# Decoder layer: blocked self-attention, cross-attention, mixture-of-experts feed-forward

A Trainium2 kernel in raw Bass, and a series of changes to it. Each change is traced through the code, then its result is given.

The kernel walks over groups of T = 4 sequences, and `walk` runs the attention steps of `STEPS` together with the 32 feed-forward chunks. The engine `pe` writes scores, values and projections into two alternating PSUM pairs and raises `pair_done`; `dve` and `act` read them and, with `pool`, prepare the next operands in SBUF. Each self-attention softmax takes a block maximum into `smax`, subtracts it into `S`, lets `act` take the exponential, and transposes the result into `Pt`. The row sums come out of the `av` matmuls as an extra column, and their reciprocals go to `rsum`, a view of the bytes of `smax`. Counting semaphores such as `s_ready`, `av_read` and `att_link` order all of this, including one `dve` instruction behind another.

## The inputs

The reference program's inputs, by name, type and shape:

~~~text
x: float32 [64, 128, 128]
ctx_768: float32 [64, 77, 96]
L0_attn_Wq: float32 [128, 128]
L0_attn_bq: float32 [128]
L0_attn_Wk: float32 [128, 128]
L0_attn_bk: float32 [128]
L0_attn_Wv: float32 [128, 128]
L0_attn_bv: float32 [128]
L0_attn_Wo: float32 [128, 128]
L0_attn_bo: float32 [128]
L0_xattn_Wq: float32 [128, 128]
L0_xattn_bq: float32 [128]
L0_xattn_Wk: float32 [96, 128]
L0_xattn_bk: float32 [128]
L0_xattn_Wv: float32 [96, 128]
L0_xattn_bv: float32 [128]
L0_ffn_w_router: float32 [128, 8]
L0_ffn_w_gating: float32 [128, 8]
L0_ffn_w_gate: float32 [8, 128, 512]
L0_ffn_w_up: float32 [8, 128, 512]
L0_ffn_w_down: float32 [8, 512, 128]
~~~

## The kernel

This version passes the check below. Parts that the changes do not touch are left out, as marked.

~~~python
from contextlib import ExitStack
import numpy as np
import concourse.bass as bass
from concourse import mybir
ALU = mybir.AluOpType
ACT = mybir.ActivationFunctionType
F32 = mybir.dt.float32
F32R = mybir.dt.float32r
BF16 = mybir.dt.bfloat16
AX = mybir.AxisListType.X
P = 128
HEADS, HD = 16, 8
CHUNK, DIL = 16, 3
QUAD = 4
NQ = HEADS // QUAD
BLK = 2 * CHUNK
PADT = 144
NLOC, NATR = 4, 5
NBLK = NLOC + NATR
T = 4
EPS = 1e-5
MASKED = -1e30
BANK = 512
SBLK = 8
VW = NLOC * HD + 1
C_ID = 0
C_HEADV = C_ID + P
C_HEADQ = C_HEADV + HEADS
C_KEEP = C_HEADQ + QUAD
C_MROW = C_KEEP
C_MCOL = C_MROW + P
C_SEL = C_MCOL + BANK
C_ALL = C_SEL + NBLK * P
def block_tokens(j):
    if j < NLOC:
        return [BLK * j + k for k in range(BLK)]
    if j < NLOC + DIL:
        return [(j - NLOC) + DIL * k for k in range(BLK)]
    r0 = j - NLOC - DIL
    return [DIL * (BLK + k % CHUNK) + r0 + k // CHUNK for k in range(BLK)]
def constants():
    c = np.zeros((P, C_ALL), np.float32)
    p = np.arange(P)
    c[:, C_ID:C_ID + P] = np.eye(P)
    c[:, C_HEADV:C_HEADV + HEADS] = (np.arange(HEADS)[None] % QUAD) == (p[:, None] // 32)
    c[:, C_HEADQ:C_HEADQ + QUAD] = np.arange(QUAD)[None] == (p[:, None] % 32) // HD
    half = (np.arange(P) % BLK) // CHUNK
    khalf = (np.arange(BANK) % BLK) // CHUNK
# ... lines 49 to 57 left out
JOBS = ["xt", "qk", "vn", "sc_last"] + [f"sc{b}" for b in range(T)] + ["vr0", "v5"]
# ... lines 59 to 62 left out
PAIR = {name: n % 2 for n, name in enumerate(JOBS)}
DONE_AT = {name: n // 2 + 1 for n, name in enumerate(JOBS)}
DONE_PER = len(JOBS) // 2
AV_PER = 3 * T
STEPS = [[[], [], []] for _ in range(32)]
# ... lines 68 to 84 left out
GATE_BANK, UP_BANK, XS_BANK = (0, 2, 2, 1), (1, 0, 0, 2), 1
DVE_ATT_LINKS = 34
DVE_FFN_LINKS = 3
def build_decoder(nc, x, ctx, cst, WqT, WkT, WvT, WoT, bq, bk, bv, bo, Wxq, Wxk, Wxv, bxq, bxk, bxv,
                  w_router, w_gating, w_gate, w_up, w_down, out):
    B, L, D = x.shape
    _, LC, DC = ctx.shape
    E, _, F = w_gate.shape
    G = B // T
    FC = F // P
    NCH = E * FC
    TOK = T * P
    SELF_SCALE = float(HD) ** -0.5
    CROSS_SCALE = float(D) ** -0.5
    PIECES = 3 * E
    assert L == P and D == P and F == 4 * P and NCH == 32 and G * T == B
    with ExitStack() as stack:
        def sb(name, shape, dt=F32):
            return stack.enter_context(nc.sbuf_tensor(name, shape, dt))
        def ps(name, shape):
            return stack.enter_context(nc.psum_tensor(name, shape, F32))
        def sem(name):
            return stack.enter_context(nc.semaphore(name))
# ... lines 108 to 112 left out
        ident = cs[:, C_ID:C_ID + P]
        headv = cs[:, C_HEADV:C_HEADV + HEADS]
        headq = cs[:, C_HEADQ:C_HEADQ + QUAD]
        wqT, wkT, wvT, woT, wxq = (sb(n, [P, P]) for n in ("wqT", "wkT", "wvT", "woT", "wxq"))
# ... lines 117 to 135 left out
        x2H, x2L = sb("x2H", [P, 512], F32R), sb("x2L", [P, 512], F32R)
        x2r = sb("x2r", [P, T, P])
        yo = sb("yo", [P, T, P])
        x_in = sb("x_in", [P, T, P])
        xb = sb("xb", [P, T, P])
        ctx_in = sb("ctx_in", [LC, T, DC])
        xT = sb("xT", [P, T, PADT])
        late = sb("late", [P, NQ * T * PADT])
        Kq = late[:, :].rearrange("p (g b t) -> p g b t", g=NQ, b=T)
        Pt = late[:, :].rearrange("p (s g j k) -> p s g j k", s=2, g=NQ, j=NBLK)
        Qr = sb("Qr", [P, T, NBLK, BLK])
        vH, vL = sb("vH", [P, TOK], F32R), sb("vL", [P, TOK], F32R)
        qo = sb("qo", [P, (2 * SBLK + T) * P])
        Qbd = qo[:, 0:2 * SBLK * P].rearrange("p (b j h k) -> p b j h k", b=2, j=SBLK, h=QUAD)
        Qbd_last = qo[:, 2 * SBLK * P:].rearrange("p (b h k) -> p b h k", b=T, h=QUAD)
        oL = qo[:, 0:TOK].rearrange("p (b c) -> p b c", b=T)
        oA = qo[:, TOK:2 * TOK].rearrange("p (b c) -> p b c", b=T)
        o5 = qo[:, 2 * TOK:3 * TOK].rearrange("p (b c) -> p b c", b=T)
        oT = qo[:, 3 * TOK:3 * TOK + T * PADT].rearrange("p (b t) -> p b t", b=T)
        big = sb("big", [P, T * NQ * NBLK * BLK])
        S = big[:, :].rearrange("p (b g j k) -> p b g j k", b=T, g=NQ, j=NBLK)
        Vbd = sb("Vbd", [P, 2, HEADS, VW])
        V5 = sb("V5", [P, T, HEADS, HD + 1])
        ctxT = sb("ctxT", [DC, T * LC])
        KxT = sb("KxT", [P, T, LC])
        at = 0
        views = []
        for width in (TOK, TOK, T * LC, TOK, TOK, TOK, TOK, TOK, TOK):
            views.append(big[:, at:at + width])
            at += width + width % 2
        assert at <= T * NQ * NBLK * BLK
        x1T, QxT = views[0], views[1].rearrange("p (b t) -> p b t", b=T)
        Px = views[2].rearrange("p (b k) -> p b k", b=T)
        PxT = views[3][0:LC, :].rearrange("p (b t) -> p b t", b=T)
        r1, r2, x1 = (views[n].rearrange("p (b d) -> p b d", b=T) for n in (4, 5, 6))
        x2T = views[7]
        Vx = views[8][0:LC, :].rearrange("p (b d) -> p b d", b=T)
        x2 = sb("x2", [P, T, P])
        cst_in = big[:, 0:C_ALL - C_KEEP]
        smax = sb("smax", [P, SBLK * NQ])
        rsum = smax[:, :].rearrange("p (s h) -> p s h", s=2)
        bst = sb("bst", [P, T, 6])
        pause = sb("pause", [P, 1])
        mv = sb("mv", [P, T, 2])
        vareps = sb("vareps", [P, T])
        rstd = sb("rstd", [P, T])
        bst3, mv3 = sb("bst3", [P, T, 6]), sb("mv3", [P, T, 2])
        vareps3, rstd3 = sb("vareps3", [P, T]), sb("rstd3", [P, T])
        xmax, xsum, xrec = sb("xmax", [P, T]), sb("xsum", [P, T]), sb("xrec", [P, T])
        lg = sb("lg", [P, 2 * T, E])
        lmax, lsum, lrec = (sb(n, [P, 2 * T]) for n in ("lmax", "lsum", "lrec"))
        cw = sb("cw", [P, T, E])
        csum, crec = sb("csum", [P, T]), sb("crec", [P, T])
        params_in = sem("params_in")
        piece_in = [sem(f"piece_in{n}") for n in range(4)]
        x_loaded, ctx_loaded, out_stored = sem("x_loaded"), sem("ctx_loaded"), sem("out_stored")
        dve_setup, pe_bias, bias_ready, act_setup = sem("dve_setup"), sem("pe_bias"), sem("bias_ready"), sem("act_setup")
        piece_hi, piece_lo = sem("piece_hi"), sem("piece_lo")
        pair_done = [sem("pair_done0"), sem("pair_done1")]
        xT_ready, q_ready, k_ready, xb_ready = sem("xT_ready"), sem("q_ready"), sem("k_ready"), sem("xb_ready")
        qbd_ready, qlast_ready, vH_ready, vL_ready = sem("qbd_ready"), sem("qlast_ready"), sem("vH_ready"), sem("vL_ready")
        ctxT_ready, kx_ready, vx_ready = sem("ctxT_ready"), sem("kx_ready"), sem("vx_ready")
        s_ready, p_ready, pt_ready = sem("s_ready"), sem("p_ready"), sem("pt_ready")
        v_ready, v5_ready, av_read = sem("v_ready"), sem("v5_ready"), sem("av_read")
        oTl_ready, oT_ready = sem("oTl_ready"), sem("oT_ready")
        var_ready, rstd_ready = sem("var_ready"), sem("rstd_ready")
        x1_ready, x1b_ready, x1T_ready, qx_ready = sem("x1_ready"), sem("x1b_ready"), sem("x1T_ready"), sem("qx_ready")
        sx_ready, ex_ready, pxT_ready = sem("sx_ready"), sem("ex_ready"), sem("pxT_ready")
        x2_ready, x2T_ready, lg_ready, elg_ready, cw_ready = (sem(n) for n in (
            "x2_ready", "x2T_ready", "lg_ready", "elg_ready", "cw_ready"))
        x2H_ready, x2L_ready, x2r_ready = sem("x2H_ready"), sem("x2L_ready"), sem("x2r_ready")
        xs_ready, xsT_done, xsH_ready, xsL_ready = sem("xs_ready"), sem("xsT_done"), sem("xsH_ready"), sem("xsL_ready")
        gate_done, up_done, down_done = sem("gate_done"), sem("up_done"), sem("down_done")
        silu_ready, h_ready, hH_ready, hL_ready = sem("silu_ready"), sem("h_ready"), sem("hH_ready"), sem("hL_ready")
        yT_ready, yt_done, r3_ready, var3_ready, rstd3_ready, out_ready = (sem(n) for n in (
            "yT_ready", "yt_done", "r3_ready", "var3_ready", "rstd3_ready", "out_ready"))
        att_link, ffn_link, setup_link = sem("att_link"), sem("ffn_link"), sem("setup_link")
        def done_at(name, g):
            return g * DONE_PER + DONE_AT[name]
        def walk(run_ffn, run_att):
            for n in range(NCH):
                for place in range(3):
                    if run_ffn:
                        run_ffn(n, place)
                    if run_att:
                        for name, *args in STEPS[n][place]:
                            run_att(name, args)
                if not run_ffn and n < PIECES:
                    run_att("piece", (n,))
        def tokens(view, j):
            if j < NLOC:
                return view[..., BLK * j:BLK * (j + 1)]
            v = view.rearrange("p b (i r) -> p b r i", r=DIL) if len(view.shape) == 3 else \
                view.rearrange("p (i r) -> p r i", r=DIL)
            if j < NLOC + DIL:
                return v[..., j - NLOC, 0:BLK]
            r = j - NLOC - DIL
            return v[..., r:r + 2, BLK:BLK + CHUNK]
# ... lines 234 to 242 left out
            def load(g, first=False):
                if not first:
                    sp.wait_ge(pair_done[PAIR["xt"]], done_at("xt", g - 1))
                    sp.wait_ge(xb_ready, 2 * (g - 1) + 1)
                sp.dma_start(x_in[:, :, :], x[bass.ds(g * T, T)].rearrange("b t d -> t b d")).then_inc(x_loaded, 16)
                sp.dma_start(ctx_in[:, :, :], ctx[bass.ds(g * T, T)].rearrange("b t d -> t b d")).then_inc(ctx_loaded, 16)
            def store(f):
                sp.wait_ge(out_ready, f + 1)
                sp.dma_start(out[bass.ds(f * T, T)].rearrange("b t d -> t b d"), yo[:, :, :]).then_inc(out_stored, 16)
# ... lines 252 to 268 left out
        def _(pe):
            nc_pe = nc.tensor
            pe.wait_ge(params_in, 16 * 18)
            pe.wait_ge(dve_setup, 1)
            nc_pe.matmul(xs_ps[:, 0:P], bv2[:, 0:1].broadcast_to([P, P]), woT[:, :], start=True, stop=False)
            nc_pe.matmul(xs_ps[:, 0:P], ones[:, :], rows[:, 0:P], start=False, stop=True)
            nc_pe.matmul(xs_ps[:, P:2 * P], ones[:, :], rows[:, P:2 * P], start=True, stop=True).then_inc(pe_bias, 1)
            pe.wait_ge(bias_ready, 1)
            def run_att(g, first=False):
                def scores(bank, operands):
                    nc_pe.matmul(bank, mrow[0:2, :], mcol[0:2, :], start=True, stop=False)
                    for n, (q, k) in enumerate(operands):
                        ins = nc_pe.matmul(bank[:, n * P:(n + 1) * P], q, k, start=False, stop=(n == len(operands) - 1))
                    return ins
                def transposes(t, src, n_out):
                    for b in range(T):
                        s = src[:, b, :]
                        k = s.shape[0]
                        ins = nc_pe.transpose(t[0:n_out, 0, b * k:(b + 1) * k], s, ident[0:k, 0:k])
                    return ins
                def step(name, args):
# ... lines 290 to 306 left out
                    elif name == "sc":
                        b, half = args
                        nm = f"sc{b}"
                        if half == 0:
                            pe.wait_ge(qbd_ready, T * g + b + 1)
                            if b == 0:
                                pe.wait_ge(vL_ready, g + 1)
                                pe.wait_ge(ctxT_ready, g + 1)
                            pe.wait_ge(s_ready, (T + 1) * g + b)
                        ins = scores(pair[PAIR[nm]][:, half, :],
                                     [(Qbd[:, b % 2, k], tokens(Kq[:, :, b, :], k))
# ... lines 318 to 333 left out
                    elif name == "vr":
# ... lines 335 to 337 left out
                        if b == 0:
                            pe.wait_ge(s_ready, (T + 1) * g + T)
                        else:
                            pe.wait_ge(av_read, AV_PER * g + 3 * b - 2)
                        t = pair[PAIR[f"vr{b}"]]
                        for k in range(2 * NLOC):
# ... lines 344 to 347 left out
                    elif name == "v5":
                        pe.wait_ge(s_ready, (T + 1) * g + T + 1)
                        t = pair[PAIR["v5"]]
                        nc_pe.matmul(t[:, 0, :], sel[:, NBLK - 1, :], vH[:, :], start=True, stop=False)
                        nc_pe.matmul(t[:, 0, :], sel[:, NBLK - 1, :], vL[:, :], start=False, stop=True).then_inc(pair_done[PAIR["v5"]], 1)
                    elif name == "av":
                        b, which = args
                        pe.wait_ge(pt_ready, T * g + b + 1)
                        pe.wait_ge(v_ready, T * g + b + 1)
                        if which == "A":
                            pe.wait_ge(v5_ready, g + 1)
                            pe.wait_ge(av_read, AV_PER * g + 3 * b)
                        t = pair[PAIR[f"av{b}{which}"]]
                        s = "LA".index(which)
                        for q in range(NQ):
                            ins = nc_pe.matmul(t[:, q // 2, (q % 2) * QUAD * VW:(q % 2 + 1) * QUAD * VW],
                                               Pt[:, b % 2, q, NLOC * s:NLOC * (s + 1), :],
                                               Vbd[:, s, QUAD * q:QUAD * (q + 1), :], start=True, stop=True)
                        ins.then_inc(pair_done[PAIR[f"av{b}{which}"]], 1)
                    elif name == "av5":
                        b, = args
                        pe.wait_ge(av_read, AV_PER * g + 3 * b + (2 if b + 1 < T else 1))
                        t = pair[PAIR[f"av{b}5"]]
                        w = QUAD * (HD + 1)
                        for q in range(NQ):
                            ins = nc_pe.matmul(t[0:BLK, 0, q * w:(q + 1) * w], Pt[:, b % 2, q, NBLK - 1, :],
                                               V5[:, b, QUAD * q:QUAD * (q + 1), :], start=True, stop=True)
                        ins.then_inc(pair_done[PAIR[f"av{b}5"]], 1)
                    elif name == "ot":
                        pe.wait_ge(av_read, AV_PER * g + AV_PER)
                        t = pair[PAIR["ot"]]
                        for s, o in enumerate((oL, oA)):
# ... lines 380 to 389 left out
                    elif name == "kv":
                        pe.wait_ge(ctxT_ready, g + 1)
                        pe.wait_ge(av_read, AV_PER * g + AV_PER - 1)
                        t = pair[PAIR["kv"]]
                        nc_pe.matmul(t[:, 0, 0:T * LC], wxk[:, :], ctxT[:, :], start=True, stop=True)
# ... lines 395 to 445 left out
            def scaled_tokens(f, e):
                pe.wait_ge(xs_ready, E * f + e + 1)
                for b in range(T):
                    ins = nc_pe.transpose(xs_ps[:, b * P:(b + 1) * P], xs[:, b, :], ident)
                ins.then_inc(xsT_done, 1)
            def three(dst, w, a, rh, rl, start, stop):
                nc_pe.matmul(dst, wH[(slice(None), *w)][:, a:a + P], rh, start=start, stop=False)
                nc_pe.matmul(dst, wH[(slice(None), *w)][:, a:a + P], rl, start=False, stop=False)
                return nc_pe.matmul(dst, wL[(slice(None), *w)][:, a:a + P], rh, start=False, stop=stop)
            def down(f, n):
                pe.wait_ge(hH_ready, NCH * f + n + 1)
                pe.wait_ge(hL_ready, NCH * f + n + 1)
                e, c = n // FC, n % FC
                three(y_ps[:, :], (2, e), c * P, hH[:, n % 2, :], hL[:, n % 2, :],
                      n == 0, n == NCH - 1).then_inc(down_done, 1)
            def transpose_y(f):
                pe.wait_ge(yT_ready, f + 1)
                for b in range(T):
                    ins = nc_pe.transpose(y_ps[:, b * P:(b + 1) * P], yo[:, b, :], ident)
                ins.then_inc(yt_done, 1)
# ... lines 466 to 519 left out
        def _(act):
# ... lines 521 to 529 left out
            def run_att(g, first=False):
                def step(name, args):
# ... lines 532 to 563 left out
                    elif name == "exps":
                        first_b, = args
                        for b in range(first_b, first_b + 2):
                            act.wait_ge(s_ready, (T + 1) * g + b + 2)
                            v = S[:, b].rearrange("p g j k -> p (g j k)")
                            sc.activation(v, v, ACT.Exp, scale=SELF_SCALE).then_inc(p_ready, 1)
# ... lines 570 to 612 left out
            def high(f, n, first=False):
                act.wait_ge(h_ready, NCH * f + n + 1)
                if n or not first:
                    act.wait_ge(down_done, NCH * f + n - 1)
                sc.copy(hH[:, n % 2, :], sh[:, n % 4, :]).then_inc(hH_ready, 1)
            def scaled_high(f, e, first=False):
                act.wait_ge(xsT_done, E * f + e + 1)
                if not first:
                    act.wait_ge(up_done, NCH * f + FC * (e - 1))
                sc.copy(xsH[:, e % 2, :], xs_ps[:, :]).then_inc(xsH_ready, 1)
            def tokens_high(g, first=False):
                act.wait_ge(x2T_ready, g + 1)
                if not first:
                    act.wait_ge(gate_done, NCH * g)
                sc.copy(x2H[:, :], x2T).then_inc(x2H_ready, 1)
            def take_y(f):
                act.wait_ge(down_done, NCH * f + NCH)
                act.wait_ge(out_stored, 16 * (f + 1))
                sc.copy(yo[:, :, :].rearrange("p b d -> p (b d)"), y_ps[:, :]).then_inc(yT_ready, 1)
# ... lines 632 to 672 left out
        def _(dve):
            ve = nc.vector
            links = [0, 0]
            def link(ins, s, base):
                which = 1 if s is ffn_link else 0
                links[which] += 1
                ins.then_inc(s, 1)
                dve.wait_ge(s, base + links[which])
            ve.memset(xT[:, :, P:PADT], 0.0)
            ve.memset(Qr[:, :, :, :], 0.0)
# ... lines 683 to 687 left out
            ve.tensor_copy(sel[:, :, :], cst_in[:, C_SEL - C_KEEP:].rearrange("p (j m) -> p j m", j=NBLK))
            ve.tensor_scalar(bv2[:, :], cols[:, 2:3], 2.0, None, ALU.mult)
            ve.tensor_scalar(bkq[:, :], headv[:, 0:NQ], cols[:, 1:2], None, ALU.mult)
            for s in range(2):
                ve.tensor_copy(Vbd[:, s, :, VW - 1], headv)
            ve.tensor_copy(V5[:, :, :, HD], headv.unsqueeze(1).broadcast_to([P, T, HEADS])).then_inc(dve_setup, 1)
            def stats(r, st, m, ve_out, do_link, base, s):
                for b in range(T):
                    ins = ve.bn_stats(st[:, b, :], r[:, b, :])
                do_link(ins, s, base)
                ve.memset(pause[:, :], 0.0)
                for b in range(T):
                    ins = ve.bn_aggr(m[:, b, :], st[:, b, :])
                do_link(ins, s, base)
                return ve.tensor_scalar(ve_out[:, :], m[:, :, 1], EPS, None, ALU.add)
            def normalise(dst, r, m, rs):
                for b in range(T):
                    ins = ve.tensor_scalar(dst[:, b, :], r[:, b, :], m[:, b, 0:1], rs[:, b:b + 1],
                                           ALU.subtract, ALU.mult)
                return ins
            def run_att(g, first=False):
                base = g * DVE_ATT_LINKS
                def lk(ins):
                    link(ins, att_link, base)
                def step(name, args):
                    if name == "qk":
                        dve.wait_ge(pair_done[PAIR["qk"]], done_at("qk", g))
                        if not first:
                            dve.wait_ge(pair_done[PAIR["av35"]], done_at("av35", g - 1))
                        for q in range(2):
                            ve.tensor_scalar(Kq[:, q, :, 0:P],
                                             pair[PAIR["qk"]][:, 1, :].rearrange("p (b t) -> p b t", b=T),
                                             headv[:, q:q + 1], bkq[:, q:q + 1], ALU.mult, ALU.add)
                    elif name == "k2":
                        for q in range(2, NQ):
                            ve.tensor_scalar(Kq[:, q, :, 0:P],
                                             pair[PAIR["qk"]][:, 1, :].rearrange("p (b t) -> p b t", b=T),
                                             headv[:, q:q + 1], bkq[:, q:q + 1], ALU.mult, ALU.add)
                        ve.tensor_copy(Kq[:, :, :, P:PADT],
                                       bkq[:, :].unsqueeze(2).unsqueeze(3).broadcast_to([P, NQ, T, PADT - P]))\
                            .then_inc(k_ready, 1)
                    elif name == "vn":
                        dve.wait_ge(vH_ready, g + 1)
                        ve.tensor_tensor(vL[:, :], pair[PAIR["vn"]][:, 0, :], vH[:, :].bitcast(F32), ALU.subtract)\
                            .then_inc(vL_ready, 1)
                    elif name == "sc" and args[1] == 1:
                        b, _ = args
                        nm = f"sc{b}"
                        dve.wait_ge(pair_done[PAIR[nm]], done_at(nm, g))
                        v = pair[PAIR[nm]][:, :, :].rearrange("p a (j q k) -> p (a j) q k", q=NQ, k=BLK)
                        m = smax[:, :].rearrange("p (j q) -> p j q", q=NQ)
                        dve.wait_ge(s_ready, (T + 1) * g + b + 1)
                        lk(ve.tensor_reduce(m, v, AX, ALU.max))
                        ve.tensor_tensor(S[:, b].rearrange("p q j k -> p j q k")[:, 0:SBLK], v,
                                         m.unsqueeze(3).broadcast_to([P, SBLK, NQ, BLK]), ALU.subtract)\
                            .then_inc(s_ready, 1)
                    elif name == "sc_last":
                        dve.wait_ge(pair_done[PAIR["sc_last"]], done_at("sc_last", g))
                        v = pair[PAIR["sc_last"]][:, 0, :].rearrange("p (b q k) -> p b q k", b=T, q=NQ)
                        m = smax[:, 0:T * NQ].rearrange("p (b q) -> p b q", b=T)
                        dve.wait_ge(av_read, AV_PER * g)
                        lk(ve.tensor_reduce(m, v, AX, ALU.max))
                        dve.wait_ge(x2L_ready, g)
                        ve.tensor_tensor(S[:, :, :, NBLK - 1, :], v, m.unsqueeze(3).broadcast_to([P, T, NQ, BLK]),
                                         ALU.subtract).then_inc(s_ready, 1)
                    elif name == "vr":
                        b, = args
                        nm = f"vr{b}"
                        dve.wait_ge(pair_done[PAIR[nm]], done_at(nm, g))
                        if b:
                            dve.wait_ge(pair_done[PAIR[f"av{b - 1}A"]], done_at(f"av{b - 1}A", g))
                        else:
                            if not first:
                                dve.wait_ge(pair_done[PAIR["av3A"]], done_at("av3A", g - 1))
                        hv = headv.unsqueeze(1).unsqueeze(3).broadcast_to([P, NLOC, HEADS, HD])
                        for s in range(2):
                            src = pair[PAIR[nm]][:, s, :].rearrange("p (k h d) -> p k h d", k=NLOC, h=HEADS)
                            dst = Vbd[:, s, :, 0:VW - 1].rearrange("p h (k d) -> p k h d", k=NLOC)
                            ins = ve.tensor_tensor(dst, src, hv, ALU.mult)
                        ins.then_inc(v_ready, 1)
                    elif name == "v5":
                        dve.wait_ge(pair_done[PAIR["v5"]], done_at("v5", g))
                        if not first:
                            dve.wait_ge(pair_done[PAIR["av35"]], done_at("av35", g - 1))
                        src = pair[PAIR["v5"]][:, 0, :].rearrange("p (b h d) -> p b h d", b=T, h=HEADS)
                        ve.tensor_tensor(V5[:, :, :, 0:HD], src,
                                         headv.unsqueeze(1).unsqueeze(3).broadcast_to([P, T, HEADS, HD]),
                                         ALU.mult).then_inc(v5_ready, 1)
                    elif name == "tr":
                        b, = args
                        dve.wait_ge(p_ready, T * g + b + 1)
                        if b == 0:
                            dve.wait_ge(pair_done[PAIR["sc3"]], done_at("sc3", g))
                        if b >= 2:
                            dve.wait_ge(pair_done[PAIR[f"av{b - 2}5"]], done_at(f"av{b - 2}5", g))
                        ve.transpose(Pt[:, b % 2].rearrange("p g j k -> p (g j k)"),
                                     S[:, b].rearrange("p g j k -> p (g j k)")).then_inc(pt_ready, 1)
                    elif name == "av":
                        b, which = args
                        nm = f"av{b}{which}"
                        dve.wait_ge(pair_done[PAIR[nm]], done_at(nm, g))
                        v = pair[PAIR[nm]][:, :, 0:2 * QUAD * VW].rearrange("p a (h c) -> p a h c", c=VW)
                        s = "LA".index(which)
                        rs = rsum[:, s, :].rearrange("p (a h) -> p a h", a=2)
                        if b == 0:
                            dve.wait_ge(s_ready, (T + 1) * g + T + 1)
                        dve.wait_ge(av_read, AV_PER * g + 3 * b)
                        lk(ve.reciprocal(rs, v[:, :, :, VW - 1]))
                        o = (oL if which == "L" else oA)[:, b, :].rearrange("p (a h d) -> p a h d", a=2, d=HD)
                        for k in range(NLOC):
                            q = slice(BLK * k, BLK * (k + 1))
                            ins = ve.tensor_tensor(o[q], v[q, :, :, HD * k:HD * (k + 1)],
                                                   rs[q].unsqueeze(3).broadcast_to([BLK, 2, HEADS // 2, HD]), ALU.mult)
                        ins.then_inc(av_read, 1)
                    elif name == "av5":
                        b, = args
                        nm = f"av{b}5"
                        dve.wait_ge(pair_done[PAIR[nm]], done_at(nm, g))
                        v = pair[PAIR[nm]][0:BLK, 0, 0:HEADS * (HD + 1)].rearrange("p (h c) -> p h c", c=HD + 1)
                        dve.wait_ge(av_read, AV_PER * g + 3 * b + 1)
                        lk(ve.reciprocal(rsum[0:BLK, 0, :], v[:, :, HD]))
                        ve.tensor_tensor(o5[0:BLK, b, :].rearrange("p (h d) -> p h d", d=HD), v[:, :, 0:HD],
                                         rsum[0:BLK, 0, :].unsqueeze(2).broadcast_to([BLK, HEADS, HD]), ALU.mult)\
                            .then_inc(av_read, 1)
                    elif name == "ot":
                        dve.wait_ge(oTl_ready, g + 1)
                        src = pair[PAIR["ot"]][:, 1, :].rearrange("p (b t) -> p b t", b=T)
                        dst = oT[:, :, :].rearrange("p b (i r) -> p b r i", r=DIL)
                        for r in range(DIL):
                            d = dst[:, :, r, 0:BLK]
                            ve.tensor_tensor(d, d, src[:, :, r * BLK:(r + 1) * BLK], ALU.add)
                        n_last = -(-(P - DIL * BLK - 1) // DIL)
                        for r in range(2):
                            d = dst[:, :, r, BLK:BLK + n_last]
                            ve.tensor_tensor(d, d, src[:, :, DIL * BLK + r * CHUNK:DIL * BLK + r * CHUNK + n_last],
                                             ALU.add)
                    elif name == "ot5":
                        dve.wait_ge(pair_done[PAIR["ot5"]], done_at("ot5", g))
                        src = pair[PAIR["ot5"]][:, 0, :].rearrange("p (b t) -> p b t", b=T)
                        n_last = (P - DIL * BLK - 2 + DIL - 1) // DIL
                        d = oT[:, :, :].rearrange("p b (i r) -> p b r i", r=DIL)[:, :, 2, BLK:BLK + n_last]
                        ve.tensor_tensor(d, d, src[:, :, CHUNK:CHUNK + n_last], ALU.add).then_inc(oT_ready, 1)
                    elif name == "wo":
                        dve.wait_ge(pair_done[PAIR["wo"]], done_at("wo", g))
                        dve.wait_ge(xb_ready, 2 * g + 1)
                        lk(ve.tensor_tensor(r1, pair[PAIR["wo"]][:, 0, :].rearrange("p (b d) -> p b d", b=T),
                                            xb[:, :, :], ALU.add))
                        stats(r1, bst, mv, vareps, link, base, att_link).then_inc(var_ready, 1)
                    elif name == "ln1":
                        dve.wait_ge(rstd_ready, 2 * g + 1)
                        normalise(x1, r1, mv, rstd).then_inc(x1_ready, 1)
                    elif name == "sx":
                        dve.wait_ge(pair_done[PAIR["sx"]], done_at("sx", g))
                        v = pair[PAIR["sx"]][:, 0, 0:T * LC].rearrange("p (b k) -> p b k", b=T)
                        lk(ve.tensor_reduce(xmax[:, :], v, AX, ALU.max))
                        ve.tensor_tensor(Px, v, xmax[:, :].unsqueeze(2).broadcast_to([P, T, LC]), ALU.subtract)\
                            .then_inc(sx_ready, 1)
                    elif name == "pt":
                        dve.wait_ge(ex_ready, g + 1)
                        lk(ve.tensor_reduce(xsum[:, :], Px, AX, ALU.add))
                        lk(ve.reciprocal(xrec[:, :], xsum[:, :]))
                    elif name == "ax":
                        dve.wait_ge(pair_done[PAIR["ax"]], done_at("ax", g))
                        dve.wait_ge(x1b_ready, g + 1)
                        for b in range(T):
                            ins = ve.scalar_tensor_tensor(r2[:, b, :], pair[PAIR["ax"]][:, 0, b * P:(b + 1) * P],
                                                          xrec[:, b:b + 1], xb[:, b, :], ALU.mult, ALU.add)
                        lk(ins)
                        stats(r2, bst, mv, vareps, link, base, att_link).then_inc(var_ready, 1)
                    elif name == "ln2":
# ... lines 858 to 863 left out
                    elif name == "rt":
                        dve.wait_ge(pair_done[PAIR["rt"]], done_at("rt", g))
                        v = pair[PAIR["rt"]][:, 0, 0:T * 2 * E].rearrange("p (s e) -> p s e", e=E)
                        lk(ve.tensor_reduce(lmax[:, :], v, AX, ALU.max))
                        ve.tensor_tensor(lg[:, :, :], v, lmax[:, :].unsqueeze(2).broadcast_to([P, 2 * T, E]),
                                         ALU.subtract).then_inc(lg_ready, 1)
                    elif name == "cw2":
                        dve.wait_ge(elg_ready, g + 1)
                        lk(ve.tensor_reduce(lsum[:, :], lg[:, :, :], AX, ALU.add))
                        lk(ve.reciprocal(lrec[:, :], lsum[:, :]))
                        lk(ve.tensor_tensor(lg[:, :, :], lg[:, :, :],
                                            lrec[:, :].unsqueeze(2).broadcast_to([P, 2 * T, E]), ALU.mult))
                        v = lg[:, :, :].rearrange("p (b s) e -> p b s e", s=2)
                        lk(ve.tensor_tensor(v[:, :, 0, :], v[:, :, 0, :], v[:, :, 1, :], ALU.mult))
                        lk(ve.tensor_reduce(csum[:, :], v[:, :, 0, :], AX, ALU.add))
                        lk(ve.tensor_scalar(csum[:, :], csum[:, :], 1e-9, None, ALU.add))
                        lk(ve.reciprocal(crec[:, :], csum[:, :]))
                        ve.tensor_tensor(cw[:, :, :], v[:, :, 0, :],
                                         crec[:, :].unsqueeze(2).broadcast_to([P, T, E]), ALU.mult).then_inc(cw_ready, 1)
                return step
            def scaled_low(f, e):
                dve.wait_ge(xsH_ready, E * f + e + 1)
                ve.tensor_tensor(xsL[:, e % 2, :], xs_ps[:, :], xsH[:, e % 2, :].bitcast(F32), ALU.subtract)\
                    .then_inc(xsL_ready, 1)
            def tokens_low(g):
                dve.wait_ge(x2H_ready, g + 1)
                ve.tensor_tensor(x2L[:, :], x2T, x2H[:, :].bitcast(F32), ALU.subtract).then_inc(x2L_ready, 1)
            def add_y(f):
                fb = f * DVE_FFN_LINKS
                links[1] = 0
                dve.wait_ge(yt_done, f + 1)
                dve.wait_ge(x2r_ready, f + 1)
                link(ve.tensor_tensor(yo[:, :, :], y_ps[:, :].rearrange("p (b d) -> p b d", b=T),
                                      x2r[:, :, :], ALU.add), ffn_link, fb)
                dve.sem_inc(r3_ready, 1)
                stats(yo, bst3, mv3, vareps3, link, fb, ffn_link).then_inc(var3_ready, 1)
                assert links[1] == DVE_FFN_LINKS, links
            def finish_y(f):
                dve.wait_ge(rstd3_ready, f + 1)
                normalise(yo, yo, mv3, rstd3).then_inc(out_ready, 1)
            def run_ffn(f, before, after):
                def chunk(n, place):
# ... lines 906 to 915 left out
                    dve.wait_ge(up_done, NCH * f + n + 1)
                    ve.tensor_tensor(sh[:, n % 4, :], sh[:, n % 4, :], ring[UP_BANK[n % FC]][:, :], ALU.mult)\
                        .then_inc(h_ready, 1)
                    if n == 2 and before is not None:
# ... lines 920 to 937 left out
        def _(pool):
            po = nc.gpsimd
            pool.wait_ge(bias_ready, 1)
            def run_att(g, first=False):
                def step(name, args):
                    if name == "xt":
                        pool.wait_ge(x_loaded, 16 * g + 16)
                        pool.wait_ge(x2_ready, g)
                        po.tensor_tensor(xb[:, :, :], x_in[:, :, :],
                                         bias_o[:, :].unsqueeze(1).broadcast_to([P, T, P]), ALU.add)\
                            .then_inc(xb_ready, 1)
                    elif name == "qe":
# ... lines 950 to 953 left out
                        else:
                            if not first:
                                pool.wait_ge(pair_done[PAIR["wo"]], done_at("wo", g - 1))
                        po.tensor_tensor(Qbd[:, b % 2], Qr[:, b, 0:SBLK].unsqueeze(2).broadcast_to([P, SBLK, QUAD, BLK]),
                                         headq.unsqueeze(1).unsqueeze(3).broadcast_to([P, SBLK, QUAD, BLK]),
                                         ALU.mult).then_inc(qbd_ready, 1)
                    elif name == "qe_last":
                        pool.wait_ge(q_ready, g + 1)
                        if not first:
                            pool.wait_ge(pair_done[PAIR["wo"]], done_at("wo", g - 1))
                        po.tensor_tensor(Qbd_last, Qr[:, :, NBLK - 1].unsqueeze(2).broadcast_to([P, T, QUAD, BLK]),
                                         headq.unsqueeze(1).unsqueeze(3).broadcast_to([P, T, QUAD, BLK]),
                                         ALU.mult).then_inc(qlast_ready, 1)
                    elif name == "pow1":
                        pool.wait_ge(var_ready, 2 * g + 1)
                        po.tensor_tensor(rstd[:, :], vareps[:, :], minus_half[:, :], ALU.pow).then_inc(rstd_ready, 1)
                    elif name == "x1t":
                        pool.wait_ge(x1_ready, g + 1)
                        po.tensor_tensor(xb[:, :, :], x1, bias_x[:, :].unsqueeze(1).broadcast_to([P, T, P]), ALU.add)\
                            .then_inc(x1b_ready, 1)
                        pool.wait_ge(x1b_ready, g + 1)
# ... lines 975 to 984 left out
            def scaled(f, e):
                pool.wait_ge(xsT_done, E * f + e)
                po.tensor_tensor(xs[:, :, :], x2[:, :, :], cw[:, :, e:e + 1].broadcast_to([P, T, P]), ALU.mult)\
                    .then_inc(xs_ready, 1)
            def low(f, n):
                pool.wait_ge(hH_ready, NCH * f + n + 1)
                po.tensor_tensor(hL[:, n % 2, :], sh[:, n % 4, :], hH[:, n % 2, :].bitcast(F32), ALU.subtract)\
                    .then_inc(hL_ready, 1)
            def raise_variance(f):
                pool.wait_ge(var3_ready, f + 1)
                po.tensor_tensor(rstd3[:, :], vareps3[:, :], minus_half[:, :], ALU.pow).then_inc(rstd3_ready, 1)
# ... lines 996 to 1024 left out
def kernel(**inputs):
# ... lines 1026 to 1037 left out
    aps = {k: nc.dram_tensor(f"in_{k}", a.shape, mybir.dt.from_np(a.dtype), kind="ExternalInput").ap()
           for k, a in arrays.items()}
    out = nc.dram_tensor("out", arrays["x"].shape, F32, kind="ExternalOutput").ap()
# ... lines 1041 to 1044 left out
~~~

## The check

Each version is built for the chip and then run in the instruction-level simulator with its race detector on. The run must end, and the outputs must be finite and agree with the reference within bounds. A version can fail by a data race (a PSUM bank conflict among them), a semaphore race, a deadlock, NaN or inf, wrong values, a read of memory that it has not written, or a refusal by the build. The simulator fills memory that was never written with NaN and refuses most reads of bytes that still belong to an earlier tile.

## Change 1, to the kernel above

~~~diff
--- before.py
+++ after.py
@@ -789,8 +789,6 @@
                         v = pair[PAIR[nm]][:, :, 0:2 * QUAD * VW].rearrange("p a (h c) -> p a h c", c=VW)
                         s = "LA".index(which)
                         rs = rsum[:, s, :].rearrange("p (a h) -> p a h", a=2)
-                        if b == 0:
-                            dve.wait_ge(s_ready, (T + 1) * g + T + 1)
                         dve.wait_ge(av_read, AV_PER * g + 3 * b)
                         lk(ve.reciprocal(rs, v[:, :, :, VW - 1]))
                         o = (oL if which == "L" else oA)[:, b, :].rearrange("p (a h d) -> p a h d", a=2, d=HD)
~~~

The change removes the wait on `s_ready` that `dve` performs in the `av` step for `b == 0`, before the `reciprocal` into `rsum`, a view of `smax`. Two things are to be checked: whether the last `sc` subtract has finished reading `smax` before that `reciprocal` writes, and whether `pair_done` for `av0L` is raised only after `pe` has passed the `s_ready` wait in its `v5` step.

`s_ready` rises once per subtract: one in `sc_last` and four in `sc`, which is T + 1 = 5 per group. The subtract for `b == 3` waits for 5g + 4 and is the fifth, so its `.then_inc(s_ready, 1)` takes the count to 5g + 5. The Trainium skill's page "PSUM — Partial Sum Buffer" says that an increment attached to an engine instruction fires on its completion, so 5g + 5 shows that this read of `smax` is over.

In `v5`, `pe` executes `pe.wait_ge(s_ready, (T + 1) * g + T + 1)`, the same 5g + 5. `JOBS` numbers the jobs, and `PAIR` (n % 2) and `DONE_AT` (n // 2 + 1) both follow that sequence. `"v5"` is entry 9; `av0L` is not among entries 0 to 9 and comes after it. Its matmuls stand behind the `v5` wait, and `dve` awaits their `pair_done` before the `reciprocal`.

`av0A` also waits for `v5_ready`, which is raised after the `v5` job. Both halves of `rsum` are therefore written after the last subtract has finished.

Verdict: it passes the check.

Result: the version passed the check.

## Change 2, to the kernel above

~~~diff
--- before.py
+++ after.py
@@ -736,7 +736,6 @@
                         dve.wait_ge(pair_done[PAIR[nm]], done_at(nm, g))
                         v = pair[PAIR[nm]][:, :, :].rearrange("p a (j q k) -> p (a j) q k", q=NQ, k=BLK)
                         m = smax[:, :].rearrange("p (j q) -> p j q", q=NQ)
-                        dve.wait_ge(s_ready, (T + 1) * g + b + 1)
                         lk(ve.tensor_reduce(m, v, AX, ALU.max))
                         ve.tensor_tensor(S[:, b].rearrange("p q j k -> p j q k")[:, 0:SBLK], v,
                                          m.unsqueeze(3).broadcast_to([P, SBLK, NQ, BLK]), ALU.subtract)\
~~~

The change removes the wait on `s_ready` that `dve` performs in the `sc` step before the `tensor_reduce` into `smax`. Two things are to be checked: whether the preceding subtract from `sc_last` or `sc` has finished reading `smax` before that `tensor_reduce` overwrites it, and whether the `s_ready` count `pe` awaits in its own `sc` step includes that preceding subtract.

The `sc_last` subtract reads `smax[:, 0:T * NQ]`, 16 columns, and raises `s_ready` on completion. The next `tensor_reduce`, in `sc` for `b == 0`, writes all 32 columns. In `sc_last` only the `tensor_reduce` is wrapped in `lk`, so the wait on `att_link` covers that instruction and not the subtract behind it. In `sc`, `dve` now waits for `pair_done[PAIR["sc0"]]` alone, so that semaphore has to carry the order.

In its `sc` step `pe` executes `pe.wait_ge(s_ready, (T + 1) * g + b)`. For `b == 0` this is 5g, while the `sc_last` subtract moves the count from 5g to 5g + 1. In the first group the awaited count is 0.

So `pe` can write the scores and raise `pair_done` while that subtract is still reading. `dve` then issues the `tensor_reduce`, which overwrites columns 0 to 15 of `smax` with no wait on the reader. Every later `b` is one short in the same way. This is a data race on `smax`.

Verdict: it fails with a data race.

Result: the version failed with a data race.

~~~text
RaceCondition: Single-core race (core 0)
WRITE(smax) without proper synchronization with prior op READ(smax) which is DVE instruction #20, but this WRITE is only synchronized with DVE instructions through #19.
Prior Instruction I-3748 : DVE TensorTensor wait:S[x2L_ready]>=0 out=[dt.float32@big_set+256:[[4608, 128], [288, 16], [1, 32]]] in=[dt.float32@pair1_set:[[1024, 128], [1, 512]], dt.float32@smax_set:[[32, 128], [1, 16], [0, 32]]] op=AluOpType.subtract  update:S[s_ready]++1
Current Instruction I-3750 : DVE TensorReduce wait:S[pair_done0]>=3 out=[dt.float32@smax_set:[[32, 128], [1, 32]]] in=[dt.float32@pair0_set:[[1024, 128], [32, 32], [1, 32]]] op=AluOpType.max axis=AxisListType.X  update:S[att_link]++1
~~~

## Change 3, on top of change 1

~~~diff
--- before.py
+++ after.py
@@ -173,7 +173,7 @@
         x2 = sb("x2", [P, T, P])
         cst_in = big[:, 0:C_ALL - C_KEEP]
         smax = sb("smax", [P, SBLK * NQ])
-        rsum = smax[:, :].rearrange("p (s h) -> p s h", s=2)
+        rsum = sb("rsum", [P, HEADS])
         bst = sb("bst", [P, T, 6])
         pause = sb("pause", [P, 1])
         mv = sb("mv", [P, T, 2])
@@ -736,7 +736,6 @@
                         dve.wait_ge(pair_done[PAIR[nm]], done_at(nm, g))
                         v = pair[PAIR[nm]][:, :, :].rearrange("p a (j q k) -> p (a j) q k", q=NQ, k=BLK)
                         m = smax[:, :].rearrange("p (j q) -> p j q", q=NQ)
-                        dve.wait_ge(s_ready, (T + 1) * g + b + 1)
                         lk(ve.tensor_reduce(m, v, AX, ALU.max))
                         ve.tensor_tensor(S[:, b].rearrange("p q j k -> p j q k")[:, 0:SBLK], v,
                                          m.unsqueeze(3).broadcast_to([P, SBLK, NQ, BLK]), ALU.subtract)\
@@ -745,7 +744,6 @@
                         dve.wait_ge(pair_done[PAIR["sc_last"]], done_at("sc_last", g))
                         v = pair[PAIR["sc_last"]][:, 0, :].rearrange("p (b q k) -> p b q k", b=T, q=NQ)
                         m = smax[:, 0:T * NQ].rearrange("p (b q) -> p b q", b=T)
-                        dve.wait_ge(av_read, AV_PER * g)
                         lk(ve.tensor_reduce(m, v, AX, ALU.max))
                         dve.wait_ge(x2L_ready, g)
                         ve.tensor_tensor(S[:, :, :, NBLK - 1, :], v, m.unsqueeze(3).broadcast_to([P, T, NQ, BLK]),
@@ -787,9 +785,7 @@
                         nm = f"av{b}{which}"
                         dve.wait_ge(pair_done[PAIR[nm]], done_at(nm, g))
                         v = pair[PAIR[nm]][:, :, 0:2 * QUAD * VW].rearrange("p a (h c) -> p a h c", c=VW)
-                        s = "LA".index(which)
-                        rs = rsum[:, s, :].rearrange("p (a h) -> p a h", a=2)
-                        dve.wait_ge(av_read, AV_PER * g + 3 * b)
+                        rs = rsum[:, :].rearrange("p (a h) -> p a h", a=2)
                         lk(ve.reciprocal(rs, v[:, :, :, VW - 1]))
                         o = (oL if which == "L" else oA)[:, b, :].rearrange("p (a h d) -> p a h d", a=2, d=HD)
                         for k in range(NLOC):
@@ -802,10 +798,9 @@
                         nm = f"av{b}5"
                         dve.wait_ge(pair_done[PAIR[nm]], done_at(nm, g))
                         v = pair[PAIR[nm]][0:BLK, 0, 0:HEADS * (HD + 1)].rearrange("p (h c) -> p h c", c=HD + 1)
-                        dve.wait_ge(av_read, AV_PER * g + 3 * b + 1)
-                        lk(ve.reciprocal(rsum[0:BLK, 0, :], v[:, :, HD]))
+                        lk(ve.reciprocal(rsum[0:BLK, :], v[:, :, HD]))
                         ve.tensor_tensor(o5[0:BLK, b, :].rearrange("p (h d) -> p h d", d=HD), v[:, :, 0:HD],
-                                         rsum[0:BLK, 0, :].unsqueeze(2).broadcast_to([BLK, HEADS, HD]), ALU.mult)\
+                                         rsum[0:BLK, :].unsqueeze(2).broadcast_to([BLK, HEADS, HD]), ALU.mult)\
                             .then_inc(av_read, 1)
                     elif name == "ot":
                         dve.wait_ge(oTl_ready, g + 1)
~~~

The change gives `rsum` its own `[P, HEADS]` buffer, shared by `av` and `av5`, and removes the `s_ready` wait in `sc` and the `av_read` waits in `sc_last`, `av` and `av5` on `dve`. Two things are to be checked: whether each `reciprocal` into `rsum` follows completion of the previous multiplies reading it, and whether each `tensor_reduce` into `smax` follows completion of the previous subtract.

`rsum` now has 16 columns that `av` L, `av` A and `av5` all write. The multiplies of `av0L` read it and raise `av_read` from 12g to 12g + 1. Before `av0A`, `pe` waits for `AV_PER * g + 3 * b`, which is 12g, and `dve` waits only for `pair_done`. Nothing in those two counts includes the `av0L` multiplies, so the next `reciprocal` is unordered against them. That is a fault, but a later one: `av` reads `Pt`, which `tr` makes from `S` after `exps` has awaited the subtracts.

The earlier fault is in `smax`. The `sc_last` subtract reads columns 0 to 15, and its completion takes `s_ready` from 5g to 5g + 1. Its `lk` covers only the `tensor_reduce` ahead of it. For `sc0`, `pe` awaits `(T + 1) * g + b`, which is 5g, and `dve` awaits only the resulting `pair_done`.

The scores can be ready while the `sc_last` subtract is still reading. The `tensor_reduce` of `sc0` then writes all 32 columns of `smax` over that read, a data race.

Verdict: it fails with a data race.

Result: the version failed with a data race.

~~~text
RaceCondition: Single-core race (core 0)
WRITE(smax) without proper synchronization with prior op READ(smax) which is DVE instruction #20, but this WRITE is only synchronized with DVE instructions through #19.
Prior Instruction I-3747 : DVE TensorTensor wait:S[x2L_ready]>=0 out=[dt.float32@big_set+256:[[4608, 128], [288, 16], [1, 32]]] in=[dt.float32@pair1_set:[[1024, 128], [1, 512]], dt.float32@smax_set:[[32, 128], [1, 16], [0, 32]]] op=AluOpType.subtract  update:S[s_ready]++1
Current Instruction I-3749 : DVE TensorReduce wait:S[pair_done0]>=3 out=[dt.float32@smax_set:[[32, 128], [1, 32]]] in=[dt.float32@pair0_set:[[1024, 128], [32, 32], [1, 32]]] op=AluOpType.max axis=AxisListType.X  update:S[att_link]++1
~~~

## Change 4, to the kernel above

~~~diff
--- before.py
+++ after.py
@@ -745,7 +745,6 @@
                         dve.wait_ge(pair_done[PAIR["sc_last"]], done_at("sc_last", g))
                         v = pair[PAIR["sc_last"]][:, 0, :].rearrange("p (b q k) -> p b q k", b=T, q=NQ)
                         m = smax[:, 0:T * NQ].rearrange("p (b q) -> p b q", b=T)
-                        dve.wait_ge(av_read, AV_PER * g)
                         lk(ve.tensor_reduce(m, v, AX, ALU.max))
                         dve.wait_ge(x2L_ready, g)
                         ve.tensor_tensor(S[:, :, :, NBLK - 1, :], v, m.unsqueeze(3).broadcast_to([P, T, NQ, BLK]),
~~~

The change removes the wait on `av_read` that `dve` performs in `sc_last` before the `tensor_reduce` into `smax`, which `rsum` views. Two things are to be checked: whether `pair_done` for `sc_last` is raised only after `pe` has passed the previous group's `av_read` wait in `ot`, and whether that wait's count covers every multiply of that group reading `rsum`.

`sc_last` is entry 3 of `JOBS`, so it uses pair 1 and `DONE_AT` gives 2. `dve` still waits for `pair_done` at g * `DONE_PER` + 2, which exceeds the g * `DONE_PER` that earlier groups supply. `walk` runs every entry of `STEPS` with one `run_att`, and a step closure belongs to one group. So `pe` passes `ot` of group g - 1, with its `pe.wait_ge(av_read, AV_PER * g + AV_PER)`, before it issues any job of group g. The `pair_done` count is reached behind that wait.

For group g - 1 the awaited value is 12(g - 1) + 12 = 12g. Per `b`, `av` L, `av` A and `av5` each raise `av_read` once, on the last multiply that reads `rsum`. That gives 3 * T = 12 increments, which is `AV_PER`, so 12g takes in every such step of the earlier groups.

This is also the value, on the same semaphore, of the deleted line. For g = 0 it is 0 and no multiply has read `rsum` yet. The `tensor_reduce` remains ordered behind those reads.

Verdict: it passes the check.

Result: the version passed the check.

## Change 5, on top of change 1

~~~diff
--- before.py
+++ after.py
@@ -745,7 +745,7 @@
                         dve.wait_ge(pair_done[PAIR["sc_last"]], done_at("sc_last", g))
                         v = pair[PAIR["sc_last"]][:, 0, :].rearrange("p (b q k) -> p b q k", b=T, q=NQ)
                         m = smax[:, 0:T * NQ].rearrange("p (b q) -> p b q", b=T)
-                        dve.wait_ge(av_read, AV_PER * g)
+                        dve.wait_ge(s_ready, (T + 1) * g)
                         lk(ve.tensor_reduce(m, v, AX, ALU.max))
                         dve.wait_ge(x2L_ready, g)
                         ve.tensor_tensor(S[:, :, :, NBLK - 1, :], v, m.unsqueeze(3).broadcast_to([P, T, NQ, BLK]),
~~~

The change makes `dve` wait in `sc_last` on `s_ready` at `(T + 1) * g` instead of `av_read` at `AV_PER * g`, before the `tensor_reduce` into `smax`. Two things are to be checked: whether `s_ready` reaches that count before group `g` adds to it, and whether the previous group's `av` and `av5` multiplies have finished reading `rsum` before that `tensor_reduce` writes the same bytes.

`s_ready` is raised by the `sc_last` subtract and by four `sc` subtracts, T + 1 = 5 per group. Groups 0 to g - 1 therefore bring it to 5g, exactly `(T + 1) * g`. These subtracts stand earlier in the stream of `dve`, while the first increment of group g is the `sc_last` subtract behind this wait. The awaited count needs nothing from group g, so `dve` cannot block on itself; for g = 0 it is 0.

The multiplies in `av` and `av5` raise `av_read`, so the new wait does not count them. The earlier wait in the step covers them: `dve.wait_ge(pair_done[PAIR["sc_last"]], done_at("sc_last", g))` needs g * `DONE_PER` + 2, more than earlier groups deliver. `pe` works through a whole `walk` of group g - 1 first, and its `ot` there awaits `av_read` at 12(g - 1) + 12 = 12g.

Three increments for each of four `b` make 12 per group, one behind every set of multiplies on `rsum`. All of them are complete when `pe` leaves `ot`, hence before the `tensor_reduce` writes `smax`.

Verdict: it passes the check.

Result: the version passed the check.
